# Reworked load and store scheduling: split first load over two queues, per-part store semaphores, paced DMAs, and reordered adds and statistics in early trips

A Trainium2 kernel in raw Bass, reviewed for correctness before it was run.

## The reference

~~~python
import numpy as np
import jax
import jax.numpy as jnp
def _softmax(x, axis=-1):
    return jax.nn.softmax(x, axis=axis)
def _gelu(x):
    return jax.nn.gelu(x, approximate=True)
def _silu(x):
    return jax.nn.silu(x)
def _sigmoid(x):
    return jax.nn.sigmoid(x)
def _layernorm(x, axis=-1, eps=1e-05):
    m = jnp.mean(x, axis=axis, keepdims=True)
    v = jnp.var(x, axis=axis, keepdims=True)
    return (x - m) / jnp.sqrt(v + eps)
def _scatter_add(tgt, idx, src, axis=0):
    return tgt.at[idx].add(src)
def _segment_sum(src, seg, n):
    return jax.ops.segment_sum(src, seg, n)
kernel_name = 'mk_conv_preact_d1_conv_nchw256_r4_00f009'
def setup_inputs(seed: int=0):
    np.random.seed(seed)
    _w = jnp.asarray
    def _rec_inputs():
        import jax
        import jax.numpy as jnp
        _gk = jax.random.key(seed)
        x = -0.0002091 + 1 * jax.random.normal(jax.random.fold_in(_gk, 1), (32, 64, 56, 56), jnp.float32)
        return x
    x = _rec_inputs()
    def _L0_conv_setup():
        import jax, jax.numpy as jnp
        import numpy as np
        BOUND = 1.0
        key = jax.random.key(seed)
        kx, kw = jax.random.split(key)
        x = jax.random.normal(kx, (32, 64, 56, 56), dtype=jnp.float32)
        fan_in = 64 * 3 * 3
        fan_out = 64 * 3 * 3
        std = 2.0 * np.sqrt(2.0 / (fan_in + fan_out))
        W = jax.random.normal(kw, (64, 64, 3, 3), dtype=jnp.float32) * std
        return {'x': x, 'W': W}
    _L0_conv_all = _L0_conv_setup()
    _L0_conv_in = {k: v for k, v in _L0_conv_all.items() if k in ('W',)}
    del _L0_conv_all
    return {'x': x, 'L0_conv_W': _L0_conv_in['W']}
def reference(x, L0_conv_W):
    import jax
    import jax.numpy as jnp
    def _L0_conv_ref(x, W):
        import jax, jax.numpy as jnp
        import numpy as np
        BOUND = 1.0
        cw = jnp.clip(W, -BOUND, BOUND)
        bw = cw + jax.lax.stop_gradient(jnp.sign(W) - cw)
        out = jax.lax.conv_general_dilated(x, bw, window_strides=(1, 1), padding=((1, 1), (1, 1)), dimension_numbers=('NCHW', 'OIHW', 'NCHW'))
        return out
    def _gn(v, G=32, eps=1e-05):
        B_, C_, H_, W_ = v.shape
        g = v.reshape(B_, G, C_ // G, H_, W_)
        m = jnp.mean(g, axis=(2, 3, 4), keepdims=True)
        s = jnp.var(g, axis=(2, 3, 4), keepdims=True)
        return ((g - m) / jnp.sqrt(s + eps)).reshape(v.shape)
    def _ln_c(v, eps=1e-06):
        m = jnp.mean(v, axis=1, keepdims=True)
        s = jnp.var(v, axis=1, keepdims=True)
        return (v - m) / jnp.sqrt(s + eps)
    def _ln_t(v, eps=1e-05):
        m = jnp.mean(v, axis=-1, keepdims=True)
        s = jnp.var(v, axis=-1, keepdims=True)
        return (v - m) / jnp.sqrt(s + eps)
    def _to_tokens(v):
        B_, C_, H_, W_ = v.shape
        return v.reshape(B_, C_, H_ * W_).transpose(0, 2, 1)
    def _from_tokens(t, like):
        B_, C_, H_, W_ = like.shape
        return t.transpose(0, 2, 1).reshape(B_, C_, H_, W_)
    x = x + _L0_conv_ref(_gn(x), L0_conv_W)
    return x
_drawn_inputs = setup_inputs
def setup_inputs(seed=0):
    import zlib
    import numpy as np
    out = dict(_drawn_inputs(seed))
    spreads = {}
    factors = {}
    for name, (base, spread) in spreads.items():
        noise = np.random.default_rng([zlib.crc32(name.encode()), seed]).standard_normal(out[name].shape)
        drawn = base * np.exp(spread * noise) if base else spread * noise
        out[name] = jnp.asarray(drawn.astype(out[name].dtype))
    for name, factor in factors.items():
        out[name] = (out[name] * factor).astype(out[name].dtype)
    return out
~~~

## The kernel before

This version passed the check below.

~~~python
from contextlib import ExitStack
from dataclasses import dataclass
import concourse.bass as bass
from concourse import mybir
F32 = mybir.dt.float32
F16 = mybir.dt.float16
ALU = mybir.AluOpType
ACT = mybir.ActivationFunctionType
GROUPS = 32
EPS = 1e-5
SCALE = 2.0 ** 9
QUARTER = 0.25 / SCALE ** 2
XRING = 8
HRING = 3
NRING = 2
AHEAD = 3
WARM_UP = 17
KEEP_WARM = 4
WINOGRAD = (3, 6, 9, 12, 14)
LOW, HIGH, ALL = slice(0, 64), slice(64, 128), slice(0, 128)
@dataclass(frozen=True)
class Block:
    pair: int
    unit: int
    bank: int
    away: bool
    first: int
    rows: int
    product: int | None = None
    @property
    def halfway(self):
        return 9 if self.product is None else 3
def conv_preact_kernel(nc: bass.Bass, x: bass.AP, w: bass.AP, out: bass.AP):
    B, C, H, W = x.shape
    CO, _, KH, KW = w.shape
    assert 2 * C == 128 and CO == C and C // GROUPS == 2 and KH == KW == 3 and H == W == 56 and B % 2 == 0
    assert (C // GROUPS) * H * W * SCALE ** 2 < 65504.0 ** 2
    HW = H * W
    TAPS = KH * KW
    BR = 7
    BN = BR * W
    STAT = 448
    NSTAT = HW // STAT
    NP = B // 2
    LAST = NP - 1
    WROW, WROWS = 25, 18
    WPAIRS = WROWS // 2
    WN = WPAIRS * W
    def home_units(k):
        if k == LAST:
            return [[(0, 7), (14, 7)], [(28, 7), (42, 4)], [(50, 3)]]
        if k in WINOGRAD:
            return [[(WROW + WROWS, 7), (WROW + WROWS + 7, 6)], [2, 1], [0, 3]]
        return [[(0, 7), (14, 7)], [(28, 7), (42, 7)]]
    def away_units(k):
        if k == LAST:
            return [[(7, 7), (21, 7)], [(35, 7), (46, 4)], [(53, 3)]]
        if k in WINOGRAD:
            return [[(0, 8), (8, 8)], [(16, 9)]]
        return [[(7, 7), (21, 7)], [(35, 7), (49, 7)]]
    def home_before(k):
        return sum(len(home_units(i)) for i in range(k))
    def away_before(k):
        return sum(len(away_units(i)) for i in range(k))
    def home_blocks_before(k, i=0):
        return (sum(len(u) for j in range(k) for u in home_units(j))
                + sum(len(u) for u in home_units(k)[:i]) if k < NP else sum(len(u) for j in range(k) for u in home_units(j)))
    def away_blocks_before(k, i=0):
        return (sum(len(u) for j in range(k) for u in away_units(j))
                + sum(len(u) for u in away_units(k)[:i]) if k < NP else sum(len(u) for j in range(k) for u in away_units(j)))
    def blocks_of(k, away):
        out = []
        for i, unit in enumerate(away_units(k) if away else home_units(k)):
            u = (away_before(k) if away else home_before(k)) + i
            for j, what in enumerate(unit):
                bank = 2 * (u % 2) + j + (4 if away else 0)
                if isinstance(what, int):
                    out.append(Block(k, u, bank, away, WROW, WROWS, what))
                else:
                    out.append(Block(k, u, bank, away, *what))
        return out
    def by_scalar(k, i):
        return k != LAST and i == (0 if k in WINOGRAD else 1)
    AWAY = [(k, i) for k in range(NP) for i in range(len(away_units(k)))]
    def moves_before(u):
        return sum(by_scalar(*AWAY[v]) for v in range(u))
    def aways_before(u):
        return sum(0 if by_scalar(k, i) else len(away_units(k)[i]) if k == LAST and i else 1 for k, i in AWAY[:u])
    def winograd_before(k):
        return sum(p < k for p in WINOGRAD)
    def chunks(k):
        if k < 2:
            return [(0, 15), (15, 29), (29, 43), (43, 56)]
        if k in WINOGRAD:
            return [(0, 26), (42, 56)]
        return [(0, 29), (29, 56)]
    def chunks_before(k):
        return sum(len(chunks(i)) for i in range(k))
    def chunks_by(k, c):
        return chunks_before(k) + c
    PIECES = [(0, 16), (16, 32), (32, 48), (48, 56)]
    NPIECE = len(PIECES)
    with ExitStack() as ctx:
        def sb(name, shape, dt):
            return ctx.enter_context(nc.sbuf_tensor(name, shape, dt))
        def sem(name):
            return ctx.enter_context(nc.semaphore(name))
        xbuf = sb("xbuf", [128, XRING, HW], F32)
        xnorm = sb("xnorm", [128, NRING, HW], F32)
        halves = sb("halves", [128, HRING, 2, HW], F16)
        moved = sb("moved", [128, 2, 2 * 8 * W], F32)
        lines = sb("lines", [128, 4 * WN], F32)
        line_halves = sb("line_halves", [128, 2, 4 * WN], F16)
        lines_norm = sb("lines_norm", [128, 4 * WN], F32)
        w_products = sb("w_products", [128, 3, KW, CO], F16)
        w_outer = sb("w_outer", [128, KW, CO], F16)
        w_raw = sb("w_raw", [CO, C * TAPS], F32)
        w_sign = sb("w_sign", [CO, C * TAPS], F16)
        w_taps = sb("w_taps", [128, KH, KW, CO], F16)
        ident = sb("ident", [CO, CO], F16)
        filler = sb("filler", [128, 448], F16)
        stats = sb("stats", [128, 2 * NSTAT, 6], F32)
        own = sb("own", [128, 2], F32)
        var, std, inv, dev, eps, warm = [sb(name, [128, 1], F32)
                                         for name in ("var", "std", "inv", "dev", "eps", "warm")]
        coef = sb("coef", [128, XRING, 3], F32)
        psum = ctx.enter_context(nc.psum_tensor("psum", [128, 8, 512], F32))
        loaded = [[sem(f"loaded{s}_{p}") for p in range(NPIECE)] for s in range(XRING)]
        stored = [sem(f"stored{s}") for s in range(XRING)]
        w_loaded = sem("w_loaded")
        w_signed = sem("w_signed")
        ident_step = sem("ident_step")
        filler_ready = sem("filler_ready")
        eps_ready = sem("eps_ready")
        w_turned = sem("w_turned")
        w_ready = sem("w_ready")
        blocks_ready = sem("blocks_ready")
        coef_step = sem("coef_step")
        var_ready = sem("var_ready")
        std_ready = sem("std_ready")
        coef_ready = sem("coef_ready")
        xnorm_early = sem("xnorm_early")
        hi_early = sem("hi_early")
        lo_early = sem("lo_early")
        xnorm_ready = sem("xnorm_ready")
        hi_ready = sem("hi_ready")
        lo_ready = sem("lo_ready")
        lines_made = sem("lines_made")
        line_hi_ready = sem("line_hi_ready")
        line_lo_ready = sem("line_lo_ready")
        line_norm_ready = sem("line_norm_ready")
        outer_ready = sem("outer_ready")
        products_ready = sem("products_ready")
        product_added = sem("product_added")
        home_conv = sem("home_conv")
        away_conv = sem("away_conv")
        home_done = sem("home_done")
        away_done = sem("away_done")
        move_done = sem("move_done")
        add_done = sem("add_done")
        def at(t, a, b):
            return t[:, a * W:b * W]
        def both(t, k):
            return t[2 * k:2 * k + 2].rearrange("b c h w -> (b c) (h w)")
        block = ctx.enter_context(nc.Block())
        ORDER = sorted(range(TAPS), key=lambda t: (abs(t // KW - 1), abs(t % KW - 1)))
        TAP_ROWS = [1, 0, 2]
        DIFF, STEP, SUM = slice(0, 2 * WN), slice(2 * WN, 3 * WN), slice(3 * WN, 4 * WN)
        def landed(k):
            return 16 * (k // XRING + 1)
        def start_load(eng, k, n):
            a, b = PIECES[n]
            eng.dma_start(at(xbuf[:, k % XRING, :], a, b), at(both(x, k), a, b)).then_inc(loaded[k % XRING][n], 16)
        @block.sync
        def _(sp):
            for n in range(NPIECE):
                start_load(sp, 0, n)
            sp.dma_start(w_raw[:], w.rearrange("o c h w -> o (c h w)")).then_inc(w_loaded, 16)
            for n in range(NPIECE):
                start_load(sp, 1, n)
            for n in range(2):
                start_load(sp, 2, n)
            def store(k, a, b):
                sp.dma_start(at(both(out, k), a, b), at(xbuf[:, k % XRING, :], a, b)).then_inc(stored[k % XRING], 16)
            def wait_away(k, i):
                u = away_before(k) + i
                if by_scalar(k, i):
                    sp.wait_ge(add_done, moves_before(u + 1))
                else:
                    sp.wait_ge(away_done, 2 * aways_before(u + 1))
            def store_part(k, n):
                if k in WINOGRAD:
                    if n == 0:
                        sp.wait_ge(home_done, home_before(k) + 1)
                        store(k, WROW + WROWS, H)
                    elif n == 1:
                        wait_away(k, 0)
                        store(k, 0, 16)
                    elif n == 2:
                        sp.wait_ge(home_done, home_before(k) + 3)
                        store(k, WROW, WROW + WROWS)
                    else:
                        wait_away(k, 1)
                        store(k, 16, WROW)
                    return
                sp.wait_ge(home_done, home_before(k) + n // 2 + 1)
                wait_away(k, n // 2)
                store(k, 14 * n, 14 * n + 14)
            def wait_part(k, n):
                if k in WINOGRAD and n == 3:
                    sp.wait_ge(home_conv, home_blocks_before(k, 1) + 2)
                elif k + n > 0:
                    sp.wait_ge(away_conv, away_blocks_before(k) + n)
            for k in range(NP):
                for n in range(NPIECE):
                    new = k + AHEAD
                    if new < NP:
                        if new >= XRING:
                            sp.wait_ge(stored[new % XRING], 64 * (new // XRING))
                        wait_part(k, n)
                        start_load(sp, new, n)
                    if n < 3 and k >= 1:
                        store_part(k - 1, n + 1)
                    elif n == 3:
                        store_part(k, 0)
                    elif n >= 1:
                        start_load(sp, 2, n + 1)
            store_part(LAST, 1)
            for n, (first, rows) in enumerate(((28, 14), (42, 8), (50, 6))):
                sp.wait_ge(home_done, home_before(LAST) + 2 + n)
                sp.wait_ge(away_done, 2 * (aways_before(away_before(LAST) + 1) + 1 + n))
                store(LAST, first, first + rows)
            for k in range(NP - XRING, NP):
                sp.wait_ge(stored[k % XRING], 64 * (k // XRING + 1) + (16 if k == NP - 1 else 0))
        @block.gpsimd
        def _(pool):
            nc.gpsimd.memset(ident[:], 0.0).then_inc(ident_step, 1)
            pool.wait_ge(ident_step, 1)
            nc.gpsimd.affine_select(out=ident[:], in_=ident[:], compare_op=ALU.not_equal, fill=1.0,
                                    base=0, pattern=[[-1, CO]], channel_multiplier=1).then_inc(ident_step, 1)
            def lo(k, c):
                a, b = chunks(k)[c]
                pool.wait_ge(xnorm_ready, chunks_by(k, c))
                pool.wait_ge(hi_ready, chunks_by(k, c))
                nc.gpsimd.tensor_tensor(at(halves[:, k % HRING, 1, :], a, b), at(xnorm[:, k % NRING, :], a, b),
                                        at(halves[:, k % HRING, 0, :], a, b), ALU.subtract).then_inc(lo_ready, 1)
            def add_away(k, i):
                u = away_before(k) + i
                m = moves_before(u)
                pool.wait_ge(move_done, 2 * (m + 1))
                slot = xbuf[:, k % XRING, :]
                if k in WINOGRAD:
                    first = away_units(k)[i][0][0]
                    rows = sum(n for _, n in away_units(k)[i])
                    away, part = at(slot, first, first + rows), moved[:, m % 2, 0:rows * W]
                else:
                    away = at(slot, 28 * i, 28 * i + 28).rearrange("p (n m) -> p n m", m=2 * BN)[:, :, BN:]
                    part = moved[:, m % 2, 0:2 * BN].rearrange("p (n m) -> p n m", m=BN)
                nc.gpsimd.tensor_tensor(away, away, part, ALU.add).then_inc(add_done, 1)
            def make_lines(k):
                s = k % XRING
                for n in (1, 2):
                    pool.wait_ge(loaded[s][n], landed(k))
                if winograd_before(k):
                    pool.wait_ge(line_norm_ready, 2 * winograd_before(k))
                pairs_of_rows = at(xbuf[:, s, :], WROW, WROW + WROWS).rearrange("p (r m) -> p r m", m=2 * W)
                odd, even = pairs_of_rows[:, :, 0:W], pairs_of_rows[:, :, W:]
                nc.gpsimd.tensor_tensor(lines[:, STEP].rearrange("p (r w) -> p r w", w=W), even, odd,
                                        ALU.subtract).then_inc(lines_made, 1)
                nc.gpsimd.tensor_tensor(lines[:, DIFF], at(xbuf[:, s, :], WROW - 1, WROW + WROWS - 1),
                                        at(xbuf[:, s, :], WROW + 1, WROW + WROWS + 1), ALU.subtract).then_inc(lines_made, 1)
                nc.gpsimd.tensor_tensor(lines[:, SUM].rearrange("p (r w) -> p r w", w=W), odd, even,
                                        ALU.add).then_inc(lines_made, 1)
            def lo_lines(k):
                n = winograd_before(k)
                if n:
                    pool.wait_ge(home_conv, home_blocks_before(WINOGRAD[n - 1], 3))
                for i, some in enumerate((slice(0, 3 * WN), SUM)):
                    pool.wait_ge(line_hi_ready, 2 * n + i + 1)
                    pool.wait_ge(line_norm_ready, 2 * n + i + 1)
                    nc.gpsimd.tensor_tensor(line_halves[:, 1, some], lines_norm[:, some], line_halves[:, 0, some],
                                            ALU.subtract).then_inc(line_lo_ready, 1)
            def weights_of_products():
                pool.wait_ge(w_ready, KH)
                middle, above, below = (w_taps[:, n] for n in range(KH))
                nc.gpsimd.tensor_tensor(w_outer[:], above, below, ALU.add).then_inc(outer_ready, 1)
                nc.gpsimd.tensor_scalar(w_products[:, 2], below, -1.0, 0.0, ALU.mult, ALU.add).then_inc(products_ready, 1)
                pool.wait_ge(outer_ready, 1)
                nc.gpsimd.tensor_tensor(w_products[:, 0], w_outer[:], middle, ALU.add).then_inc(products_ready, 1)
                nc.gpsimd.tensor_tensor(w_products[:, 1], w_outer[:], middle, ALU.subtract).then_inc(products_ready, 1)
            for k in range(NP):
                if k >= 2 and k - 2 not in WINOGRAD:
                    add_away(k - 2, 1)
                for c in range(len(chunks(k))):
                    if (k, c) != (0, 0):
                        lo(k, c)
                if k == 0:
                    weights_of_products()
                if k + 1 in WINOGRAD:
                    make_lines(k + 1)
                if k in WINOGRAD:
                    lo_lines(k)
                if k - 1 in WINOGRAD:
                    add_away(k - 1, 0)
            if LAST - 1 not in WINOGRAD:
                add_away(LAST - 1, 1)
        @block.scalar
        def _(act):
            act.wait_ge(eps_ready, 1)
            nc.scalar.activation(warm[:], eps[:], ACT.Sqrt, bias=eps[:])
            act.wait_ge(w_loaded, 16)
            nc.scalar.sign(w_sign[:], w_raw[:]).then_inc(w_signed, 1)
            def deviation(k):
                act.wait_ge(var_ready, k + 1)
                nc.scalar.activation(std[:], own[:, 1:2], ACT.Sqrt, bias=eps[:], scale=QUARTER).then_inc(std_ready, 1)
            def normalise(k, c):
                a, b = chunks(k)[c]
                s = k % XRING
                nc.scalar.activation(at(xnorm[:, k % NRING, :], a, b), at(xbuf[:, s, :], a, b), ACT.Identity,
                                     bias=coef[:, s, 1:2], scale=coef[:, s, 0:1]).then_inc(xnorm_ready, 1)
            def hi(k, c):
                a, b = chunks(k)[c]
                s = k % XRING
                nc.scalar.activation(at(halves[:, k % HRING, 0, :], a, b), at(xbuf[:, s, :], a, b), ACT.Identity,
                                     bias=coef[:, s, 1:2], scale=coef[:, s, 0:1]).then_inc(hi_ready, 1)
            def move_away(k, i):
                u = away_before(k) + i
                m = moves_before(u)
                bank = 4 + 2 * (u % 2)
                act.wait_ge(away_conv, away_blocks_before(k, i + 1))
                if m >= 2:
                    act.wait_ge(add_done, m - 1)
                unit = away_units(k)[i]
                size = unit[0][1] * W
                for here, there in ((LOW, HIGH), (HIGH, LOW)):
                    nc.scalar.mul(moved[here, m % 2, 0:len(unit) * size].rearrange("p (n m) -> p n m", m=size),
                                  psum[there, bank:bank + len(unit), 0:size], 1.0 / SCALE).then_inc(move_done, 1)
            def line_upper(k):
                n = winograd_before(k)
                s = k % XRING
                act.wait_ge(lines_made, 3 * n + 2)
                if n:
                    act.wait_ge(home_conv, home_blocks_before(WINOGRAD[n - 1], 3))
                nc.scalar.activation(line_halves[:, 0, 0:3 * WN], lines[:, 0:3 * WN], ACT.Identity,
                                     scale=coef[:, s, 0:1]).then_inc(line_hi_ready, 1)
                if n:
                    act.wait_ge(line_lo_ready, 2 * n)
                nc.scalar.activation(lines_norm[:, 0:3 * WN], lines[:, 0:3 * WN], ACT.Identity,
                                     scale=coef[:, s, 0:1]).then_inc(line_norm_ready, 1)
                act.wait_ge(lines_made, 3 * n + 3)
                nc.scalar.activation(line_halves[:, 0, SUM], lines[:, SUM], ACT.Identity,
                                     bias=coef[:, s, 2:3], scale=coef[:, s, 0:1]).then_inc(line_hi_ready, 1)
                nc.scalar.activation(lines_norm[:, SUM], lines[:, SUM], ACT.Identity,
                                     bias=coef[:, s, 2:3], scale=coef[:, s, 0:1]).then_inc(line_norm_ready, 1)
            deviation(0)
            def w_copy(n):
                nc.scalar.copy(w_taps[:, n], psum[:, n, 0:KW * CO].rearrange("p (t o) -> p t o", o=CO)).then_inc(w_ready, 1)
            act.wait_ge(w_turned, 1)
            for n in range(KH):
                w_copy(n)
            for k in range(NP):
                if k >= 2 and k - 2 not in WINOGRAD:
                    move_away(k - 2, 1)
                act.wait_ge(coef_ready, 3 * (k + 1))
                if k >= HRING:
                    act.wait_ge(home_conv, home_blocks_before(k - HRING + 1))
                    act.wait_ge(away_conv, away_blocks_before(k - HRING + 1))
                if k >= NRING:
                    act.wait_ge(lo_ready, chunks_before(k - NRING + 1) - 1)
                for c in range(len(chunks(k))):
                    if (k, c) != (0, 0):
                        hi(k, c)
                        normalise(k, c)
                if k in WINOGRAD:
                    line_upper(k)
                if k + 1 < NP:
                    deviation(k + 1)
                if k - 1 in WINOGRAD:
                    move_away(k - 1, 0)
            if LAST - 1 not in WINOGRAD:
                move_away(LAST - 1, 1)
        @block.vector
        def _(dve):
            nc.vector.memset(eps[:], EPS * QUARTER).then_inc(eps_ready, 1)
            nc.vector.memset(filler[:], 1.0).then_inc(filler_ready, 1)
            def pair_stats(k, some):
                s = k % XRING
                for n in some:
                    if n % 2 == 0:
                        dve.wait_ge(loaded[s][n // 2], landed(k))
                    nc.vector.bn_stats(stats[:, n, :], xbuf[:, s, n * STAT:(n + 1) * STAT]).then_inc(blocks_ready, 1)
            def aggregate(k):
                dve.wait_ge(blocks_ready, NSTAT * (k + 1))
                nc.vector.stream_shuffle(stats[:, NSTAT:2 * NSTAT, :], stats[:, 0:NSTAT, :],
                                         [i ^ 1 for i in range(32)]).then_inc(coef_step, 1)
                dve.wait_ge(coef_step, 4 * k + 1)
                nc.vector.bn_aggr(own[:], stats[:]).then_inc(var_ready, 1)
                dve.wait_ge(var_ready, k + 1)
                nc.vector.tensor_scalar(var[:], own[:, 1:2], QUARTER, EPS * QUARTER,
                                        ALU.mult, ALU.add).then_inc(coef_step, 1)
            def scale(k):
                s = k % XRING
                dve.wait_ge(std_ready, k + 1)
                nc.vector.reciprocal(inv[:], std[:]).then_inc(coef_step, 1)
                dve.wait_ge(coef_step, 4 * k + 3)
                nc.vector.tensor_scalar(dev[:], var[:], inv[:], std[:], ALU.mult, ALU.add).then_inc(coef_step, 1)
                dve.wait_ge(coef_step, 4 * k + 4)
                nc.vector.reciprocal(coef[:, s, 0:1], dev[:]).then_inc(coef_ready, 1)
                dve.wait_ge(coef_ready, 3 * k + 1)
                nc.vector.tensor_scalar(coef[:, s, 1:2], own[:, 0:1], -1.0, coef[:, s, 0:1],
                                        ALU.mult, ALU.mult).then_inc(coef_ready, 1)
                nc.vector.tensor_scalar(coef[:, s, 2:3], own[:, 0:1], -2.0, coef[:, s, 0:1],
                                        ALU.mult, ALU.mult).then_inc(coef_ready, 1)
            def early_chunk():
                a, b = chunks(0)[0]
                dve.wait_ge(coef_ready, 2)
                nc.vector.tensor_scalar(at(halves[:, 0, 0, :], a, b), at(xbuf[:, 0, :], a, b),
                                        coef[:, 0, 0:1], coef[:, 0, 1:2], ALU.mult, ALU.add).then_inc(hi_early, 1)
                nc.vector.tensor_scalar(at(xnorm[:, 0, :], a, b), at(xbuf[:, 0, :], a, b),
                                        coef[:, 0, 0:1], coef[:, 0, 1:2], ALU.mult, ALU.add).then_inc(xnorm_early, 1)
                dve.wait_ge(hi_early, 1)
                dve.wait_ge(xnorm_early, 1)
                nc.vector.tensor_tensor(at(halves[:, 0, 1, :], a, b), at(xnorm[:, 0, :], a, b),
                                        at(halves[:, 0, 0, :], a, b), ALU.subtract).then_inc(lo_early, 1)
            def add_rows(k, bank, first, rows):
                part = at(xbuf[:, k % XRING, :], first, first + rows)
                return nc.vector.scalar_tensor_tensor(part, psum[:, bank, 0:rows * W], 1.0 / SCALE, part, ALU.mult, ALU.add)
            def add_home(k, i):
                u = home_before(k) + i
                bank = 2 * (u % 2)
                dve.wait_ge(home_conv, home_blocks_before(k, i + 1))
                if k in WINOGRAD:
                    (first, rows), (second, fewer) = home_units(k)[i]
                    add_rows(k, bank, first, rows)
                    add_rows(k, bank + 1, second, fewer).then_inc(home_done, 1)
                    return
                both_rows = at(xbuf[:, k % XRING, :], 28 * i, 28 * i + 28).rearrange("p (n m) -> p n m", m=2 * BN)[:, :, 0:BN]
                nc.vector.scalar_tensor_tensor(both_rows, psum[:, bank:bank + 2, 0:BN], 1.0 / SCALE, both_rows,
                                               ALU.mult, ALU.add).then_inc(home_done, 1)
            def add_away(k, i):
                u = away_before(k) + i
                bank = 4 + 2 * (u % 2)
                dve.wait_ge(away_conv, away_blocks_before(k, i + 1))
                if k in WINOGRAD:
                    first, rows = away_units(k)[i][0]
                    part, made = at(xbuf[:, k % XRING, :], first, first + rows), psum[:, bank, 0:rows * W]
                else:
                    part = at(xbuf[:, k % XRING, :], 28 * i, 28 * i + 28).rearrange("p (n m) -> p n m", m=2 * BN)[:, :, BN:]
                    made = psum[:, bank:bank + 2, 0:BN]
                for here, there in ((LOW, HIGH), (HIGH, LOW)):
                    nc.vector.scalar_tensor_tensor(part[here], made[there], 1.0 / SCALE,
                                                   part[here], ALU.mult, ALU.add).then_inc(away_done, 1)
            def add_last(n, home, away):
                dve.wait_ge(home_conv, home_blocks_before(LAST, 1) + n + 1)
                add_rows(LAST, home.bank, home.first, home.rows).then_inc(home_done, 1)
                dve.wait_ge(away_conv, away_blocks_before(LAST, 1) + n + 1)
                part = at(xbuf[:, LAST % XRING, :], away.first, away.first + away.rows)
                for here, there in ((LOW, HIGH), (HIGH, LOW)):
                    nc.vector.scalar_tensor_tensor(part[here], psum[there, away.bank, 0:away.rows * W], 1.0 / SCALE,
                                                   part[here], ALU.mult, ALU.add).then_inc(away_done, 1)
            def add_product(k, row, bank, factor):
                part = at(xbuf[:, k % XRING, :], WROW, WROW + WROWS).rearrange("p (r m) -> p r m", m=2 * W)[:, :, row * W:(row + 1) * W]
                made = psum[:, bank, 0:WN].rearrange("p (r w) -> p r w", w=W)
                return nc.vector.scalar_tensor_tensor(part, made, factor / SCALE, part, ALU.mult, ALU.add)
            def add_inner(k):
                bank = 2 * ((home_before(k) + 1) % 2)
                n = winograd_before(k)
                dve.wait_ge(home_conv, home_blocks_before(k, 1) + 1)
                add_product(k, 0, bank, 0.5).then_inc(product_added, 1)
                add_product(k, 1, bank, -0.5).then_inc(product_added, 1)
                dve.wait_ge(home_conv, home_blocks_before(k, 1) + 2)
                dve.wait_ge(product_added, 3 * n + 1)
                add_product(k, 0, bank + 1, 0.5).then_inc(product_added, 1)
                dve.wait_ge(product_added, 3 * n + 2)
                add_product(k, 1, bank + 1, 0.5).then_inc(home_done, 1)
            def add_outer(k):
                bank = 2 * ((home_before(k) + 2) % 2)
                dve.wait_ge(home_conv, home_blocks_before(k, 3))
                dve.wait_ge(product_added, 3 * (winograd_before(k) + 1))
                add_product(k, 0, bank, 1.0)
                dve.wait_ge(home_done, home_before(k) + 2)
                add_product(k, 1, bank + 1, 1.0).then_inc(home_done, 1)
            for k in range(2):
                pair_stats(k, range(NSTAT))
                aggregate(k)
                scale(k)
                if k == 0:
                    early_chunk()
            for k in range(NP):
                if 1 <= k < NP - 1:
                    scale(k + 1)
                if k >= 1 and k - 1 not in WINOGRAD:
                    add_home(k - 1, 1)
                if k - 1 in WINOGRAD:
                    add_outer(k - 1)
                    add_away(k - 1, 1)
                if 1 <= k < NP - 2:
                    pair_stats(k + 2, range(NSTAT))
                add_home(k, 0)
                if k not in WINOGRAD:
                    add_away(k, 0)
                if k == 0:
                    pair_stats(2, range(NSTAT))
                if k < NP - 2:
                    aggregate(k + 2)
                if k in WINOGRAD:
                    add_inner(k)
            for n, (home, away) in enumerate(zip(blocks_of(LAST, False)[2:], blocks_of(LAST, True)[2:])):
                add_last(n, home, away)
        @block.tensor
        def _(pe):
            def warm(rounds):
                for _ in range(rounds):
                    for n, (lanes, cols) in enumerate(((LOW, LOW), (HIGH, HIGH), (LOW, HIGH), (HIGH, LOW))):
                        pe.matmul(psum[cols, 3 + 4 * (n // 2), 0:448], filler[lanes, 0:CO], filler[lanes, :],
                                  start=True, stop=True)
            pe.wait_ge(loaded[0][0], 16)
            pe.wait_ge(filler_ready, 1)
            warm(WARM_UP)
            pe.wait_ge(ident_step, 2)
            pe.wait_ge(w_signed, 1)
            turned = w_sign[:].rearrange("o (c t) -> o t c", t=TAPS)
            for n, ky in enumerate(TAP_ROWS):
                for kx in range(KW):
                    for lanes in (LOW, HIGH):
                        mm = pe.matmul(psum[lanes, n, kx * CO:(kx + 1) * CO],
                                       turned[:, ky * KW + kx, :], ident[:], start=True, stop=True)
            mm.then_inc(w_turned, 1)
            warm(KEEP_WARM)
            def wait_bank(b):
                if b.unit < 2:
                    return
                if not b.away:
                    pe.wait_ge(home_done, b.unit - 1)
                elif by_scalar(*AWAY[b.unit - 2]):
                    pe.wait_ge(move_done, 2 * moves_before(b.unit - 1))
                else:
                    pe.wait_ge(away_done, 2 * aways_before(b.unit - 1))
            def last_chunk(b):
                k = b.pair
                return next(n for n, (a, z) in enumerate(chunks(k)) if min(b.first + b.rows, H - 1) < z)
            def wait_upper(b):
                k = b.pair
                if b.product is None:
                    if (k, last_chunk(b)) == (0, 0):
                        pe.wait_ge(hi_early, 1)
                    else:
                        pe.wait_ge(hi_ready, chunks_by(k, last_chunk(b)))
                else:
                    pe.wait_ge(products_ready, 3)
                    pe.wait_ge(line_hi_ready, 2 * winograd_before(k) + (2 if b.product == 1 else 1))
            def wait_lower(b):
                k = b.pair
                if b.product is not None:
                    pe.wait_ge(line_lo_ready, 2 * winograd_before(k) + (2 if b.product == 1 else 1))
                elif (k, last_chunk(b)) == (0, 0):
                    pe.wait_ge(lo_early, 1)
                else:
                    pe.wait_ge(lo_ready, chunks_by(k, last_chunk(b)))
            def step(b, n):
                half, m = divmod(n, b.halfway)
                if n == 0:
                    wait_bank(b)
                    wait_upper(b)
                    if b == blocks_of(0, False)[0]:
                        pe.wait_ge(w_ready, 1)
                if (n, b) == (KW, blocks_of(0, False)[0]):
                    pe.wait_ge(w_ready, KH)
                if n == b.halfway:
                    wait_lower(b)
                first_step, last_step = n == 0, n == 2 * b.halfway - 1
                for lanes, cols in ((LOW, HIGH), (HIGH, LOW)) if b.away else ((LOW, LOW), (HIGH, HIGH)):
                    if b.product is None:
                        t = ORDER[m]
                        dy, dx = t // KW - 1, t % KW - 1
                        r0, r1 = max(b.first, -dy), min(b.first + b.rows, H - dy)
                        outs = psum[cols, b.bank, (r0 - b.first) * W:(r1 - b.first) * W].rearrange("p (h w) -> p h w", w=W)
                        ins = at(halves[lanes, b.pair % HRING, half, :], r0 + dy, r1 + dy).rearrange("p (h w) -> p h w", w=W)
                        weights = w_taps[lanes, TAP_ROWS.index(dy + 1), dx + 1, :]
                    else:
                        dx = (0, -1, 1)[m]
                        outs = psum[cols, b.bank, 0:WN].rearrange("p (h w) -> p h w", w=W)
                        if b.product in (0, 3):
                            both_rows = line_halves[lanes, half, DIFF].rearrange("p (h m) -> p h m", m=2 * W)
                            ins = both_rows[:, :, 0:W] if b.product == 0 else both_rows[:, :, W:]
                        else:
                            ins = line_halves[lanes, half, STEP if b.product == 2 else SUM].rearrange("p (h w) -> p h w", w=W)
                        if b.product == 0:
                            weights = w_taps[lanes, TAP_ROWS.index(0), dx + 1, :]
                        else:
                            weights = w_products[lanes, b.product - 1, dx + 1, :]
                    left, right = max(0, -dx), min(W, W - dx)
                    mm = pe.matmul(outs[:, :, left:right], weights, ins[:, :, left + dx:right + dx],
                                   start=first_step, stop=last_step)
                if last_step:
                    mm.then_inc(away_conv if b.away else home_conv, 1)
            def columns(b):
                return b.rows * W if b.product is None else WN
            for k in range(NP):
                home, away = blocks_of(k, False), blocks_of(k, True)
                home_time = away_time = 0
                h = a = home_step = away_step = 0
                if k == 0:
                    for half in range(2):
                        for here, there in zip(home[:2], away[:2]):
                            for n in range(half * TAPS, (half + 1) * TAPS):
                                step(here, n)
                                step(there, n)
                    h = a = 2
                while h < len(home) or a < len(away):
                    if h < len(home) and (a == len(away) or home_time <= away_time):
                        step(home[h], home_step)
                        home_time += columns(home[h])
                        h, home_step = (h, home_step + 1) if home_step + 1 < 2 * home[h].halfway else (h + 1, 0)
                    else:
                        step(away[a], away_step)
                        away_time += columns(away[a])
                        a, away_step = (a, away_step + 1) if away_step + 1 < 2 * away[a].halfway else (a + 1, 0)
_INS = ["x", "L0_conv_W"]
def kernel(**inputs):
    import numpy as _np
    import concourse.bacc as _bacc
    from concourse import mybir as _mybir
    from concourse.bass_utils import run_bass_kernel_spmd as _run
    nc = _bacc.Bacc("TRN2", target_bir_lowering=False, num_devices=1)
    arrays, args = {}, []
    for name in _INS:
        a = _np.ascontiguousarray(inputs[name])
        arrays[f"in_{name}_dram"] = a
        args.append(nc.dram_tensor(f"in_{name}_dram", a.shape, _mybir.dt.from_np(a.dtype), kind="ExternalInput").ap())
    shape = tuple(inputs["x"].shape)
    args.append(nc.dram_tensor("out_0_dram", shape, _mybir.dt.float32, kind="ExternalOutput").ap())
    conv_preact_kernel(nc, *args)
    r = _run(nc, [arrays], core_ids=[0])
    return r.results[0]["out_0_dram"]
~~~

## The change

The change shortens the start of the kernel by cutting the first pair's load into five pieces, issued from the sync and scalar queues with one semaphore each, so that statistics can start after eight rows. Loads from pair 2 on, and the stores apart from the last pair's closing three, are paced: each waits for the transfer issued three earlier, so that only a few are in flight at once. Stores are grouped by finished unit and each part of a ring slot gets its own semaphore. Two early pieces of compute, GpSimd's add before the first Winograd pair and VectorE's statistics of pair 3, are moved so that urgent work goes first.

~~~diff
--- before.py
+++ after.py
@@ -99,8 +99,9 @@
     def chunks_by(k, c):
         return chunks_before(k) + c
     PIECES = [(0, 16), (16, 32), (32, 48), (48, 56)]
     NPIECE = len(PIECES)
+    FIRST = [(0, 8), (8, 24), (24, 40), (40, 48), (48, 56)]
     with ExitStack() as ctx:
         def sb(name, shape, dt):
             return ctx.enter_context(nc.sbuf_tensor(name, shape, dt))
         def sem(name):
@@ -125,9 +126,10 @@
                                          for name in ("var", "std", "inv", "dev", "eps", "warm")]
         coef = sb("coef", [128, XRING, 3], F32)
         psum = ctx.enter_context(nc.psum_tensor("psum", [128, 8, 512], F32))
         loaded = [[sem(f"loaded{s}_{p}") for p in range(NPIECE)] for s in range(XRING)]
-        stored = [sem(f"stored{s}") for s in range(XRING)]
+        stored = [[sem(f"stored{s}_{n}") for n in range(5)] for s in range(XRING)]
+        first_loaded = [sem(f"first_loaded{n}") for n in range(len(FIRST))]
         w_loaded = sem("w_loaded")
         w_signed = sem("w_signed")
         ident_step = sem("ident_step")
         filler_ready = sem("filler_ready")
@@ -166,73 +168,85 @@
         ORDER = sorted(range(TAPS), key=lambda t: (abs(t // KW - 1), abs(t % KW - 1)))
         TAP_ROWS = [1, 0, 2]
         DIFF, STEP, SUM = slice(0, 2 * WN), slice(2 * WN, 3 * WN), slice(3 * WN, 4 * WN)
         def landed(k):
+            return 16 * (k // XRING + (k % XRING > 0))
+        def left(k):
             return 16 * (k // XRING + 1)
+        def start_first(eng, n):
+            a, b = FIRST[n]
+            eng.dma_start(at(xbuf[:, 0, :], a, b), at(both(x, 0), a, b)).then_inc(first_loaded[n], 16)
         def start_load(eng, k, n):
             a, b = PIECES[n]
             eng.dma_start(at(xbuf[:, k % XRING, :], a, b), at(both(x, k), a, b)).then_inc(loaded[k % XRING][n], 16)
         @block.sync
         def _(sp):
-            for n in range(NPIECE):
-                start_load(sp, 0, n)
+            for n in (0, 2, 4):
+                start_first(sp, n)
             sp.dma_start(w_raw[:], w.rearrange("o c h w -> o (c h w)")).then_inc(w_loaded, 16)
             for n in range(NPIECE):
                 start_load(sp, 1, n)
-            for n in range(2):
-                start_load(sp, 2, n)
-            def store(k, a, b):
-                sp.dma_start(at(both(out, k), a, b), at(xbuf[:, k % XRING, :], a, b)).then_inc(stored[k % XRING], 16)
+            ended = [(loaded[1][n], 16) for n in range(NPIECE)]
+            def load(k, n):
+                sp.wait_ge(*ended[-3])
+                start_load(sp, k, n)
+                ended.append((loaded[k % XRING][n], landed(k)))
+            def store(k, n, a, b):
+                sp.dma_start(at(both(out, k), a, b), at(xbuf[:, k % XRING, :], a, b)).then_inc(stored[k % XRING][n], 16)
             def wait_away(k, i):
                 u = away_before(k) + i
                 if by_scalar(k, i):
                     sp.wait_ge(add_done, moves_before(u + 1))
                 else:
                     sp.wait_ge(away_done, 2 * aways_before(u + 1))
-            def store_part(k, n):
+            def paced_store(k, n, a, b):
+                sp.wait_ge(*ended[-3])
+                store(k, n, a, b)
+                ended.append((stored[k % XRING][n], left(k)))
+            def store_unit(k, i):
                 if k in WINOGRAD:
-                    if n == 0:
+                    if i == 0:
                         sp.wait_ge(home_done, home_before(k) + 1)
-                        store(k, WROW + WROWS, H)
-                    elif n == 1:
-                        wait_away(k, 0)
-                        store(k, 0, 16)
-                    elif n == 2:
-                        sp.wait_ge(home_done, home_before(k) + 3)
-                        store(k, WROW, WROW + WROWS)
-                    else:
-                        wait_away(k, 1)
-                        store(k, 16, WROW)
+                        paced_store(k, 0, WROW + WROWS, H)
+                        return
+                    wait_away(k, 0)
+                    paced_store(k, 1, 0, 16)
+                    sp.wait_ge(home_done, home_before(k) + 3)
+                    wait_away(k, 1)
+                    paced_store(k, 2, 16, WROW + 9)
+                    paced_store(k, 3, WROW + 9, WROW + WROWS)
                     return
-                sp.wait_ge(home_done, home_before(k) + n // 2 + 1)
-                wait_away(k, n // 2)
-                store(k, 14 * n, 14 * n + 14)
-            def wait_part(k, n):
-                if k in WINOGRAD and n == 3:
-                    sp.wait_ge(home_conv, home_blocks_before(k, 1) + 2)
-                elif k + n > 0:
-                    sp.wait_ge(away_conv, away_blocks_before(k) + n)
+                sp.wait_ge(home_done, home_before(k) + i + 1)
+                wait_away(k, i)
+                paced_store(k, 2 * i, 28 * i, 28 * i + 14)
+                paced_store(k, 2 * i + 1, 28 * i + 14, 28 * i + 28)
+            for n in range(NPIECE):
+                load(2, n)
             for k in range(NP):
-                for n in range(NPIECE):
-                    new = k + AHEAD
-                    if new < NP:
-                        if new >= XRING:
-                            sp.wait_ge(stored[new % XRING], 64 * (new // XRING))
-                        wait_part(k, n)
-                        start_load(sp, new, n)
-                    if n < 3 and k >= 1:
-                        store_part(k - 1, n + 1)
-                    elif n == 3:
-                        store_part(k, 0)
-                    elif n >= 1:
-                        start_load(sp, 2, n + 1)
-            store_part(LAST, 1)
+                new = k + AHEAD
+                if new < NP:
+                    if new >= XRING:
+                        for n in range(4):
+                            sp.wait_ge(stored[new % XRING][n], left(new - XRING))
+                    if k:
+                        sp.wait_ge(away_conv, away_blocks_before(k))
+                    load(new, 0)
+                    load(new, 1)
+                if new < NP:
+                    sp.wait_ge(away_conv, away_blocks_before(k) + 2)
+                    load(new, 2)
+                    load(new, 3)
+                if k >= 1:
+                    store_unit(k - 1, 1)
+                store_unit(k, 0)
             for n, (first, rows) in enumerate(((28, 14), (42, 8), (50, 6))):
                 sp.wait_ge(home_done, home_before(LAST) + 2 + n)
                 sp.wait_ge(away_done, 2 * (aways_before(away_before(LAST) + 1) + 1 + n))
-                store(LAST, first, first + rows)
+                store(LAST, 2 + n, first, first + rows)
             for k in range(NP - XRING, NP):
-                sp.wait_ge(stored[k % XRING], 64 * (k // XRING + 1) + (16 if k == NP - 1 else 0))
+                for n in range(4):
+                    sp.wait_ge(stored[k % XRING][n], left(k))
+            sp.wait_ge(stored[LAST % XRING][4], 16)
         @block.gpsimd
         def _(pool):
             nc.gpsimd.memset(ident[:], 0.0).then_inc(ident_step, 1)
             pool.wait_ge(ident_step, 1)
@@ -288,13 +302,15 @@
                 pool.wait_ge(outer_ready, 1)
                 nc.gpsimd.tensor_tensor(w_products[:, 0], w_outer[:], middle, ALU.add).then_inc(products_ready, 1)
                 nc.gpsimd.tensor_tensor(w_products[:, 1], w_outer[:], middle, ALU.subtract).then_inc(products_ready, 1)
             for k in range(NP):
-                if k >= 2 and k - 2 not in WINOGRAD:
+                if k >= 2 and k - 2 not in WINOGRAD and k != WINOGRAD[0]:
                     add_away(k - 2, 1)
                 for c in range(len(chunks(k))):
                     if (k, c) != (0, 0):
                         lo(k, c)
+                if k >= 2 and k - 2 not in WINOGRAD and k == WINOGRAD[0]:
+                    add_away(k - 2, 1)
                 if k == 0:
                     weights_of_products()
                 if k + 1 in WINOGRAD:
                     make_lines(k + 1)
@@ -305,8 +321,10 @@
             if LAST - 1 not in WINOGRAD:
                 add_away(LAST - 1, 1)
         @block.scalar
         def _(act):
+            for n in (1, 3):
+                start_first(act, n)
             act.wait_ge(eps_ready, 1)
             nc.scalar.activation(warm[:], eps[:], ACT.Sqrt, bias=eps[:])
             act.wait_ge(w_loaded, 16)
             nc.scalar.sign(w_sign[:], w_raw[:]).then_inc(w_signed, 1)
@@ -385,9 +403,11 @@
             nc.vector.memset(filler[:], 1.0).then_inc(filler_ready, 1)
             def pair_stats(k, some):
                 s = k % XRING
                 for n in some:
-                    if n % 2 == 0:
+                    if k == 0:
+                        dve.wait_ge(first_loaded[next(i for i, (_, end) in enumerate(FIRST) if (n + 1) * STAT <= end * W)], 16)
+                    elif n % 2 == 0:
                         dve.wait_ge(loaded[s][n // 2], landed(k))
                     nc.vector.bn_stats(stats[:, n, :], xbuf[:, s, n * STAT:(n + 1) * STAT]).then_inc(blocks_ready, 1)
             def aggregate(k):
                 dve.wait_ge(blocks_ready, NSTAT * (k + 1))
@@ -493,13 +513,17 @@
                     add_home(k - 1, 1)
                 if k - 1 in WINOGRAD:
                     add_outer(k - 1)
                     add_away(k - 1, 1)
-                if 1 <= k < NP - 2:
+                if k == 1:
+                    pair_stats(3, range(4))
+                elif 1 <= k < NP - 2:
                     pair_stats(k + 2, range(NSTAT))
                 add_home(k, 0)
                 if k not in WINOGRAD:
                     add_away(k, 0)
+                if k == 1:
+                    pair_stats(3, range(4, NSTAT))
                 if k == 0:
                     pair_stats(2, range(NSTAT))
                 if k < NP - 2:
                     aggregate(k + 2)
@@ -513,9 +537,9 @@
                 for _ in range(rounds):
                     for n, (lanes, cols) in enumerate(((LOW, LOW), (HIGH, HIGH), (LOW, HIGH), (HIGH, LOW))):
                         pe.matmul(psum[cols, 3 + 4 * (n // 2), 0:448], filler[lanes, 0:CO], filler[lanes, :],
                                   start=True, stop=True)
-            pe.wait_ge(loaded[0][0], 16)
+            pe.wait_ge(first_loaded[0], 16)
             pe.wait_ge(filler_ready, 1)
             warm(WARM_UP)
             pe.wait_ge(ident_step, 2)
             pe.wait_ge(w_signed, 1)
~~~

## The check

The check is the build for the chip, then a run in the instruction-level simulator with its race detector on. The run must end, and the outputs must be finite and agree with the reference within bounds. The ways it can end:

A. it passes
B. a data race: two accesses to the same memory (SBUF, PSUM or DRAM) that nothing orders, a PSUM bank conflict among them
C. a semaphore race: a wait that different increments can meet, or an increment or clear that is not ordered with a wait and can change what the wait sees
D. deadlock or hang: instructions wait on each other for ever, whether the build finds the cycle, the simulator stops, or the run times out
E. NaN or inf turns up in an output or on the way
F. wrong values: finite, but they differ from the reference by more than the check allows
G. a read of memory that was never written or still holds another tile's data, or an access out of bounds
H. the build refuses the kernel: no space, an operand or instruction that the hardware rules do not allow, or a check of the builder such as low-precision accumulation
I. the chip stops the program with an error

## The review, before the run

**First load.** `FIRST` ends at rows 8, 24, 40, 48 and 56. A `bn_stats` block covers rows 8n to 8n+8. The `next(...)` lookup gives pieces 0,1,1,2,2,3,4 for n=0..6, and each block lies wholly inside its piece. SP issues pieces 0, 2, 4 and ACT issues 1, 3 before any wait. ScalarE reads slot 0 only after `coef_ready`, which follows all seven waits on VectorE.

**`landed`.** `loaded[0][n]` is now first incremented by pair 8, and `landed(8)` is 16. For slots 1..7 the values stay 16 and 32. Pair 0 never uses `landed`. `make_lines` waits on pairs 3, 6, 9, 12, 14, none of them in slot 0.

**Store semaphores.** Every pair stores parts 0..3 once.
- Ordinary pairs store four 14-row parts, two per unit.
- Winograd pairs store 43–56, 0–16, 16–34 and 34–43, which is all 56 rows. The last two wait for both `home_before(k) + 3` and `wait_away(k, 1)`.
- `LAST` stores parts 0 and 1 in the loop, then 2, 3 and 4.

Slot reuse waits for all four parts at `left(new - XRING)` = 16. No pair before `LAST` uses part 4. The final waits are 32 on each of the 32 semaphores, plus 16 on `stored[7][4]`. A semaphore's second increment is issued only after its first was waited for, so no wait can be met by a mixture.

**Pacing.** `ended` starts with four entries, so `ended[-3]` exists. Each entry is a transfer SP itself has already issued, with the right absolute value. These waits cannot close a cycle.

**Deadlock through SP's order.** This deserves the least trust.
- VectorE's trip k needs pair k+2, loaded in SP's trip k-1 ahead of that trip's stores.
- What blocks it is `store_unit(k-3, 1)` and `store_unit(k-2, 0)` from SP's trip k-2.
- These need VectorE's trip k-2, and either GpSimd's add at trip k-1 or, for a Winograd pair, the add at the end of trip k-2.
- ScalarE's matching move needs statistics that VectorE finished by trip k-3.
- Every edge points to an earlier VectorE trip.
- For k=1, `loaded[3][0]` and `[1]` have no compute wait. `[2]` and `[3]` need only `away_conv` 2, from pair 0's first two away blocks.

**Moved GpSimd add.** Only k=3 changes, and `add_away(1, 1)` now follows `lo(3, c)`.
- `lo(3)` needs `scale(3)`, at the start of VectorE's trip 2, and ScalarE's trip 3, neither of which waits for this add.
- The first ScalarE wait on its count is `move_away(3, 0)`, which wants `add_done` 2 at the end of trip 4.
- The order of adds stays (0,1), (1,1), (2,1), (3,0), so `moved` alternates as before.
- `lo(3)` still reuses pair 0's half buffer only after `hi_ready`, behind ScalarE's `home_conv` and `away_conv` waits.

**Split statistics.** `range(4)` and `range(4, NSTAT)` give seven blocks. `aggregate(3)` needs 28, and 7×4 = 28. The blocks wait for pieces 0, 1 and then 2, 3. Trip 1's adds touch slots 0 and 1, not slot 3. The earlier readers of `stats` were waited for inside `aggregate(2)`.

**Load over old data.** The store parts cover the whole slot, and each store waits for the adds, which follow the convolutions and hence the reads by ScalarE and GpSimd. Dropping `wait_part` loses pacing only.

**Names and resources.** `left(k)` is shadowed in `step`, but there it is a local assigned before use. Semaphores grow from 71 to 108 declared; the Trainium skill's main page gives 256 per core. SBUF allocations, PSUM banks and numerics are unchanged.

The residual risks are an unseen semaphore reservation in the builder and a timing-dependent conflict exposed by the earlier start.

A 90%, B 3%, C 2%, D 2%, E 0.3%, F 0.7%, G 0.5%, H 1.3%, I 0.2%.

Forecast: A.

## The result

The version passed the check. It also gave the right result on a Trainium2 chip.

## Why

**Counts for slot 0.** Pair 0 now arrives through `first_loaded`, so `loaded[0][n]` is raised only once, by pair 8. `landed` returns `16 * (k // XRING + (k % XRING > 0))`, which is 16 for pair 8 and 16 or 32 for the pairs of slots 1 to 7. Keeping the old formula would have asked for 32 from a semaphore that only reaches 16. VectorE's `pair_stats(8, ...)` would then have waited for ever (not run).

**First load.** Seven `bn_stats` blocks of eight rows look up pieces 0, 1, 1, 2, 2, 3, 4, and each block ends inside its piece. Every piece has its own semaphore, although SP and ACT both issue pieces. With one shared semaphore, a count of 16 would not have named a piece. The Trainium skill's DMA page says that transfers in flight on one semaphore can fill each other's count.

**Store parts.** Each pair raises `stored[s][0..3]` once, and `LAST` also raises part 4. Reuse of a slot waits for all four with `left(new - XRING)`, which is 16 in every case. The closing waits are 32 on parts 0 to 3 and 16 on `stored[LAST % XRING][4]`. A Winograd pair's part 2, rows 16 to 34, mixes rows added from an away unit with rows added from the products. It is issued after both `sp.wait_ge(home_done, home_before(k) + 3)` and `wait_away(k, 1)`. With `wait_away(k, 1)` missing, the store could have read rows before their last add (not run).

**Pacing.** `sp.wait_ge(*ended[-3])` names a transfer that SP issued earlier, with its absolute value. Since `ended` starts with four entries, the index is valid at the first `load(2, 0)`. These waits hold SP only until transfers already under way have landed.

**SP's order.** In SP's trip, the loads come first, then `store_unit(k - 1, 1)` and `store_unit(k, 0)`. VectorE's trip k reads pair k+2, which SP loads in its trip k-1.
- The stores of SP's trip k-2 come before those loads. They need VectorE's work up to trip k-2, and GpSimd's add in trip k-1 at the latest.
- Pieces 2 and 3 also wait for `away_blocks_before(k) + 2`, counted at SP's trip k-1. Those are the first two away blocks of pair k-1. That pair's coefficients are ready by VectorE's trip k-2, and the PSUM banks that VectorE drains for it are drained by trip k-1.

No edge leads to VectorE's trip k or a later one, so no cycle closes.

**Moved GpSimd add.** Only k = 3 changes: `add_away(1, 1)` follows `lo(3, c)`. The waits of `lo(3, c)` lead to ScalarE's trip 3 and VectorE's `scale(3)` in trip 2, and neither needs this add. In ScalarE's code `move_away(2, 1)` asks for `add_done` 1, and `move_away(3, 0)`, at the end of trip 4, asks for 2. So ScalarE's first wait that needs the moved add comes later in its code than the work the add depends on. SP also waits for it, in `store_unit(1, 1)`, after it has issued the load of pair 3 that the add depends on. The order of adds stays (0,1), (1,1), (2,1), (3,0), so the two halves of `moved` alternate as before.

**Split statistics.** `range(4)` and `range(4, NSTAT)` still give seven blocks. `aggregate(3)` waits for 28, which is 7 × 4. The adds between the two parts touch slot 1, while the statistics read slot 3.

**What is not settled.** The earlier version passed, this one passed, and it was right on the chip. No run leaves out a single part, so the pass does not show which waits are strictly needed. No timing is shown either, so whether the pacing helps is open.

## On a chip

A simulator pass leaves open the real order and timing of DMA completion: the Trainium skill's DMA page says that completion is not FIFO per issuing engine and that only the full count means the data has landed, and the code waits for full counts. The chip run here gave the right result; nothing shown tells how many runs that was or how the timing compares.

## The review in hindsight

The forecast was right. Two steps decided it. One was the recount of the semaphores whose history changed: `landed(8)` is 16 because pair 0 no longer raises `loaded[0][n]`. The other was tracing SP's new order of loads and stores back to earlier VectorE trips.

The deadlock trace has one gap. It says "Every edge points to an earlier VectorE trip" after following only the stores. The wait before pieces 2 and 3, `away_blocks_before(k) + 2` counted at SP's trip k-1, is worked out for one early pair alone. For a general trip it leads through PE to the bank drains of earlier units. For a Winograd pair, PE also takes product steps of the next home unit before the second away block ends, so `add_home` of the pair before is needed too. That add lies in VectorE's trip k-1, so the conclusion stands, but the step was not written out.

## What to carry to other kernels

When a transfer is moved to a new semaphore, recount every later wait on the old one, because each later round has lost one increment. When one queue issues both loads and stores, list its waits in code order and follow each back through the other engines, the compute waits between the loads included, until it ends in an earlier trip. Give each transfer that is waited for by itself a semaphore that no other transfer in flight raises, and wait for its full count.
